# Embedding lookup, pairwise field dot products and a three-layer MLP

A Trainium2 kernel in raw Bass, and a series of changes to it. Each change is traced through the code, then its result is given.

For each tile of 128 samples, GpSimd gathers the rows of the unselected fields by indirect DMA into the `rows` ring, in quads of up to four rows; the PE transposes each quad, VectorE copies half 0 and ScalarE half 1 into `emb_t`. The selected tables stay in SBUF as `sel_high` plus `sel_low` and are looked up by one-hot matmuls, one job per table and pair of tiles. `gram` then forms all dot products between fields, which are copied out, spread and packed with the dense context, and pass through three matmul layers to `y`. Every order between engines comes from explicit semaphores: `rows_loaded` announces a gathered quad, `transposed` frees its ring slots, and `onehot_built`, `half_selected` and `sel_copied` pace the selection jobs.

## The inputs

The reference program's inputs, by name, type and shape:

~~~text
dense_ctx: float32 [2048, 16]
ids: int32 [2048, 32]
tbl_0: float32 [1000, 256]
tbl_1: float32 [1000, 256]
tbl_2: float32 [1250, 256]
tbl_3: float32 [1250, 256]
tbl_4: float32 [1000, 256]
tbl_5: float32 [1000, 256]
tbl_6: float32 [1000, 256]
tbl_7: float32 [1000, 256]
tbl_8: float32 [1000, 256]
tbl_9: float32 [12500, 256]
tbl_10: float32 [12500, 256]
tbl_11: float32 [1250, 256]
tbl_12: float32 [1250, 256]
tbl_13: float32 [1250, 256]
tbl_14: float32 [1250, 256]
tbl_15: float32 [1000, 256]
tbl_16: float32 [12500, 256]
tbl_17: float32 [1250, 256]
tbl_18: float32 [12500, 256]
tbl_19: float32 [1000, 256]
tbl_20: float32 [1000, 256]
tbl_21: float32 [1250, 256]
tbl_22: float32 [1000, 256]
tbl_23: float32 [1250, 256]
tbl_24: float32 [1000, 256]
tbl_25: float32 [12500, 256]
tbl_26: float32 [12500, 256]
tbl_27: float32 [1000, 256]
tbl_28: float32 [1250, 256]
tbl_29: float32 [12500, 256]
tbl_30: float32 [12500, 256]
tbl_31: float32 [1000, 256]
W_top1: float32 [512, 512]
b_top1: float32 [512]
W_top2: float32 [512, 256]
b_top2: float32 [256]
W_top3: float32 [256, 1]
~~~

## The kernel

This version passes the check below.

~~~python
import concourse.bass as bass
from concourse import mybir
from contextlib import ExitStack
P = 128
D_HALVES = 2
QUAD = 4
PAIR = 2
DMA = 16
SELECTED = (20, 22, 24, 27, 31)
SELECT_CHUNKS = 8
RING = 28
SPRAY = 16
TILED = 2
EARLY = 2
AHEAD = 4
def field_order(fields):
    return [f for f in range(fields) if f not in SELECTED] + list(SELECTED)
def squares(fields):
    first, side = 0, fields // 2
    while side:
        yield first, side
        first += fields // 2 * side
        side //= 2
def rows_of_w1(fields, features):
    order, rows = field_order(fields), []
    for _, side in squares(fields):
        for b in range(fields // 2 // side):
            for a in range(2 * b * side, (2 * b + 1) * side):
                for c in range((2 * b + 1) * side, (2 * b + 2) * side):
                    i, j = sorted((order[a], order[c]))
                    rows.append(i * (fields - 1) - i * (i - 1) // 2 + j - i - 1)
    return rows + list(range(len(rows), features))
def build(nc, dense_ctx, ids, ids_by_field, table_row_numbers, tables, w1, b1, w2, b2, w3, y):
    f32, i32, u32, f32r = mybir.dt.float32, mybir.dt.int32, mybir.dt.uint32, mybir.dt.float32r
    ALU, ACT = mybir.AluOpType, mybir.ActivationFunctionType
    batch, fields = ids.shape
    width = tables[0].shape[1]
    ctx_width = dense_ctx.shape[1]
    h1, h2 = w1.shape[1], w2.shape[1]
    pairs_of_fields = fields * (fields - 1) // 2
    features = pairs_of_fields + ctx_width
    tiles = batch // P
    groups = P // QUAD
    firsts = fields - 1
    bank_groups = 8
    fills = groups // bank_groups
    fills_each = fills // 2
    k1, m1, m2 = features // P, h1 // P, h2 // P
    assert width == D_HALVES * P and features == k1 * P and fields == groups == P // QUAD
    assert k1 == 4 and m1 == 4 and m2 == 2 and tiles % PAIR == 0 and fills == 4
    order = field_order(fields)
    n_sel = len(SELECTED)
    n_rows = fields - n_sel
    pair_cols = PAIR * P
    select_rows = tables[SELECTED[0]].shape[0] // SELECT_CHUNKS
    part = SELECT_CHUNKS // 2
    sprayed_rows = select_rows // SPRAY * SPRAY
    assert all(tables[f].shape[0] == SELECT_CHUNKS * select_rows for f in SELECTED) and select_rows <= P
    quads = -(-n_rows // QUAD)
    def places(k):
        return range(k * QUAD, min((k + 1) * QUAD, n_rows))
    quad_sems = RING // QUAD + 1
    every_quad = [(t, k) for t in range(tiles) for k in range(quads)]
    def slots(g):
        t, k = every_quad[g]
        return [(t * n_rows + place) % RING for place in places(k)]
    def quad_of_row(j):
        t, place = divmod(j, n_rows)
        return t * quads + place // QUAD
    def rows_landed(g):
        return sum(len(places(every_quad[i][1])) for i in range(g % quad_sems, g + 1, quad_sems))
    def jobs(t):
        p, at = (t + 1) // PAIR, range(0, EARLY) if t % PAIR else range(EARLY, n_sel)
        if t == 0:
            at = range(0, n_sel)
        return [(p, i) for i in at] if p < tiles // PAIR else []
    def job_number(p, i):
        return p * n_sel + i
    def jobs_in_bank(bank, p):
        return len(range(bank, (p + 1) * n_sel, 2))
    turns_at_start = quads + AHEAD
    turns_odd, turns_even = 6, 8
    def quad_turned(t, at):
        pairs_before, odd = divmod(t - 1, PAIR)
        g = turns_at_start + pairs_before * (turns_odd + turns_even) + odd * turns_odd + at
        return g if g < len(every_quad) else None
    with ExitStack() as ctx:
        def sbuf(name, shape, dt=f32):
            return ctx.enter_context(nc.sbuf_tensor(name, shape, dt))
        def psum(name, shape):
            return ctx.enter_context(nc.psum_tensor(name, shape, f32))
        def sem(name):
            return ctx.enter_context(nc.semaphore(name))
        ids_sb = sbuf("ids_sb", [P, tiles, fields], i32)
        rows = sbuf("rows", [P, RING, width])
        emb_t = [sbuf(f"emb_t{u}", [P, D_HALVES, P, fields]) for u in range(PAIR)]
        dots_sb = sbuf("dots", [P, firsts * groups])
        dots = dots_sb[:].rearrange("p (f g) -> p f g", g=groups)
        packed = dots_sb[:, 0:features]
        dots_t = sbuf("dots_t", [P, (fields + 1) * fields])
        feat_t = dots_t[:, 0:k1 * P].rearrange("p (k s) -> p k s", s=P)
        hid1_t = dots_t[:, k1 * P:(k1 + m1) * P].rearrange("p (k s) -> p k s", s=P)
        hid2_t = sbuf("hid2_t", [P, m2, P])
        y_sb = hid2_t[0:1, 0, :]
        ctx_sb = sbuf("ctx_sb", [P, tiles, ctx_width])
        w1_sb = sbuf("w1_sb", [P, k1, h1])
        w2_sb = sbuf("w2_sb", [P, m1, h2])
        w3_sb = sbuf("w3_sb", [P, m2])
        b1_sb = sbuf("b1_sb", [P, m1])
        b2_sb = sbuf("b2_sb", [P, m2])
        ident = sbuf("ident", [P, P])
        sel_high = sbuf("sel_high", [select_rows, n_sel, SELECT_CHUNKS, width], f32r)
        sel_at = -(-nc.sbuf_base // 32) * 32
        sel_low = sbuf("sel_low", [select_rows, n_sel, SELECT_CHUNKS, width], f32r)
        sel_raw = nc.alloc_sbuf_tensor_at("sel_raw", [select_rows, n_sel, SELECT_CHUNKS * width], f32, offset=sel_at)
        sel_ids = [sbuf(f"sel_ids{s}", [P, pair_cols], i32) for s in range(2)]
        onehot = sbuf("onehot", [select_rows, SELECT_CHUNKS, pair_cols], f32r)
        row_numbers = sbuf("row_numbers", [select_rows, SELECT_CHUNKS])
        tr_ps = [[psum(f"tr_ps{h}{b}", [P, QUAD, P]) for b in range(2)] for h in range(D_HALVES)]
        gram_ps = [psum(f"gram_ps{k}", [P, QUAD * P]) for k in range(2)]
        gram_out = [gram_ps[k][:, 0:bank_groups * TILED * firsts].rearrange("p (g n) -> p g n", g=bank_groups)
                    for k in range(2)]
        mlp_ps = gram_ps
        sel_ps = [psum(f"sel_ps{b}", [P, D_HALVES, pair_cols]) for b in range(2)]
        ids_loaded = [sem(f"ids_loaded{i}") for i in range(2)]
        rows_loaded = [sem(f"rows_loaded{r}") for r in range(quad_sems)]
        tables_loaded = [sem(f"tables_loaded{n}") for n in range(n_sel)]
        numbers_loaded = sem("numbers_loaded")
        tables_high = sem("tables_high")
        tables_split = sem("tables_split")
        sel_ids_loaded = [sem(f"sel_ids_loaded{s}") for s in range(2)]
        onehot_built = [sem(f"onehot_built{s}") for s in range(2)]
        half_selected = [sem(f"half_selected{s}") for s in range(2)]
        sel_copied = [[sem(f"sel_copied{b}{u}") for u in range(PAIR)] for b in range(2)]
        weights_loaded = sem("weights_loaded")
        ctx_loaded = sem("ctx_loaded")
        ident_filled = sem("ident_filled")
        ident_ready = sem("ident_ready")
        transposed = [sem(f"transposed{h}") for h in range(D_HALVES)]
        emb_copied = [sem(f"emb_copied{h}") for h in range(D_HALVES)]
        gram_done = [sem(f"gram_done{k}") for k in range(2)]
        dots_copied = [sem(f"dots_copied{k}") for k in range(2)]
        dots_spread = sem("dots_spread")
        packed_ready = [sem(f"packed_ready{k}") for k in range(2)]
        turned = [sem(f"turned{k}") for k in range(2)]
        feat_copied = [sem(f"feat_copied{k}") for k in range(2)]
        layer1_done = [sem(f"layer1_done{k}") for k in range(2)]
        hid1_copied = [sem(f"hid1_copied{k}") for k in range(2)]
        layer2_done = [sem(f"layer2_done{k}") for k in range(2)]
        hid2_copied = [sem(f"hid2_copied{k}") for k in range(2)]
        layer3_done = sem("layer3_done")
        y_copied = sem("y_copied")
        y_stored = sem("y_stored")
        def wait(eng, s, value):
            if value > 0:
                eng.wait_ge(s, value)
        block = ctx.enter_context(nc.Block())
        @block.sync
        def _(sp):
            def load_sel_ids(p, i):
                j = job_number(p, i)
                wait(sp, onehot_built[1], j - 1)
                f = SELECTED[i]
                sp.dma_start(sel_ids[j % 2][:], ids_by_field[f:f + 1, p * pair_cols:(p + 1) * pair_cols]
                             .to_broadcast([P, pair_cols])).then_inc(sel_ids_loaded[j % 2], DMA)
            def load_table(n):
                table = tables[SELECTED[n]].rearrange("(p c) w -> p (c w)", c=SELECT_CHUNKS)
                sp.dma_start(sel_raw[0:sprayed_rows, n, :], table[0:sprayed_rows, :]).then_inc(tables_loaded[n], DMA)
                sp.dma_start(sel_raw[sprayed_rows:select_rows, n, :], table[sprayed_rows:select_rows, :]
                             ).then_inc(tables_loaded[n], DMA)
            sp.dma_start(ids_sb[:, 0, :], ids[0:P, :]).then_inc(ids_loaded[0], DMA)
            sp.dma_start(ids_sb[:, 1:tiles, :], ids[P:batch, :].rearrange("(t p) f -> p t f", p=P)
                         ).then_inc(ids_loaded[1], DMA)
            sp.dma_start(row_numbers[:], table_row_numbers).then_inc(numbers_loaded, DMA)
            for job in jobs(0)[:2]:
                load_sel_ids(*job)
            load_table(0)
            for n in range(1, n_sel):
                sp.wait_ge(rows_loaded[(n - 1) % quad_sems], rows_landed(n - 1) * DMA)
                load_table(n)
            sp.dma_start(w1_sb[:], w1.rearrange("(k p) n -> p k n", p=P)).then_inc(weights_loaded, DMA)
            sp.dma_start(w2_sb[:], w2.rearrange("(k p) n -> p k n", p=P)).then_inc(weights_loaded, DMA)
            sp.dma_start(ctx_sb[:], dense_ctx.rearrange("(t p) n -> p t n", p=P)).then_inc(ctx_loaded, DMA)
            for job in jobs(0)[2:4]:
                load_sel_ids(*job)
            with nc.allow_non_contiguous_dma(reason="columns of a few hundred words, once"):
                sp.dma_start(w3_sb[:], w3.rearrange("(k p) o -> p (k o)", p=P)).then_inc(weights_loaded, DMA)
                sp.dma_start(b1_sb[:], b1.rearrange("(k p) -> p k", p=P)).then_inc(weights_loaded, DMA)
                sp.dma_start(b2_sb[:], b2.rearrange("(k p) -> p k", p=P)).then_inc(weights_loaded, DMA)
            for job in jobs(0)[4:]:
                load_sel_ids(*job)
            for job in jobs(1):
                load_sel_ids(*job)
            for t in range(1, tiles + 1):
                sooner = 2 if t % PAIR else 1
                for job in jobs(t + 1)[:sooner]:
                    load_sel_ids(*job)
                sp.wait_ge(y_copied, t)
                sp.dma_start(y[(t - 1) * P:t * P, :].rearrange("s o -> o s"), y_sb).then_inc(y_stored, DMA)
                for job in jobs(t + 1)[sooner:]:
                    load_sel_ids(*job)
            sp.wait_ge(y_stored, DMA * tiles)
        @block.gpsimd
        def _(pool):
            nc.gpsimd.memset(ident[:], 1.0).then_inc(ident_filled, 1)
            pool.wait_ge(ident_filled, 1)
            nc.gpsimd.affine_select(out=ident[:], in_=ident[:], compare_op=ALU.is_equal, fill=0.0, base=0,
                                    pattern=[[-1, P]], channel_multiplier=1).then_inc(ident_ready, 1)
            freed = 0
            for g, (t, k) in enumerate(every_quad):
                if k == 0 and t < 2:
                    pool.wait_ge(ids_loaded[t], DMA)
                for slot, place in zip(slots(g), places(k)):
                    j = t * n_rows + place - RING
                    if j >= 0 and quad_of_row(j) >= freed:
                        freed = quad_of_row(j) + 1
                        pool.wait_ge(transposed[1], freed)
                    f = order[place]
                    pool.indirect_dma_start(
                        out=rows[:, slot, :], out_offset=None, in_=tables[f],
                        in_offset=bass.IndirectOffsetOnAxis(ap=ids_sb[:, t, f:f + 1].bitcast(u32), axis=0),
                    ).then_inc(rows_loaded[g % quad_sems], DMA)
        @block.tensor
        def _(pe):
            def transpose(g, h):
                if g is None:
                    return
                if h == 0:
                    pe.wait_ge(rows_loaded[g % quad_sems], rows_landed(g) * DMA)
                wait(pe, emb_copied[h], g - 1)
                for j, slot in enumerate(slots(g)):
                    last = nc.tensor.transpose(tr_ps[h][g % 2][:, j, :], rows[:, slot, h * P:(h + 1) * P], ident[:])
                last.then_inc(transposed[h], 1)
            def gram(t, fill):
                u, k, turn_of_bank = t % PAIR, fill % 2, fill // 2
                if fill == 0:
                    for h in range(D_HALVES):
                        pe.wait_ge(emb_copied[h], (t + 1) * quads)
                    for b in range(2):
                        pe.wait_ge(sel_copied[b][u], jobs_in_bank(b, t // PAIR))
                if turn_of_bank:
                    pe.wait_ge(dots_copied[k], t * fills_each + turn_of_bank)
                elif k == 0:
                    wait(pe, y_copied, t)
                else:
                    wait(pe, hid2_copied[1], t)
                for g in range(bank_groups):
                    s = (fill * bank_groups + g) * QUAD
                    for h in range(D_HALVES):
                        for c in range(0, QUAD, TILED):
                            own = emb_t[u][:, h, s + c:s + c + TILED, :]
                            last = nc.tensor.matmul(gram_out[k][c * fields:(c + TILED) * fields, g, :],
                                                    own.rearrange("p s f -> p (s f)"), own[:, :, 0:firsts],
                                                    start=(h == 0), stop=(h == D_HALVES - 1))
                last.then_inc(gram_done[k], 1)
            def turn(t):
                for k in range(2):
                    pe.wait_ge(dots_copied[k], (t + 1) * fills_each)
                    pe.wait_ge(packed_ready[k], t + 1)
                for i in range(k1):
                    k, j = i * 2 // k1, i % (k1 // 2)
                    last = nc.tensor.transpose(mlp_ps[k][:, j * P:(j + 1) * P], packed[:, i * P:(i + 1) * P],
                                               ident[:])
                    if j == k1 // 2 - 1:
                        last.then_inc(turned[k], 1)
            def layer1(t):
                for k in range(2):
                    pe.wait_ge(feat_copied[k], t + 1)
                for m in range(m1):
                    k, at = m * 2 // m1, (m % (m1 // 2)) * P
                    for i in range(k1):
                        last = nc.tensor.matmul(mlp_ps[k][:, at:at + P], w1_sb[:, i, m * P:(m + 1) * P],
                                                feat_t[:, i, :], start=(i == 0), stop=(i == k1 - 1))
                    if m % (m1 // 2) == m1 // 2 - 1:
                        last.then_inc(layer1_done[k], 1)
            def layer2(t):
                for k in range(2):
                    pe.wait_ge(hid1_copied[k], t + 1)
                for m in range(m2):
                    for i in range(m1):
                        last = nc.tensor.matmul(mlp_ps[m][:, 0:P], w2_sb[:, i, m * P:(m + 1) * P],
                                                hid1_t[:, i, :], start=(i == 0), stop=(i == m1 - 1))
                    last.then_inc(layer2_done[m], 1)
            def layer3(t):
                for k in range(2):
                    pe.wait_ge(hid2_copied[k], t + 1)
                for i in range(m2):
                    last = nc.tensor.matmul(mlp_ps[0][0:1, 0:P], w3_sb[:, i:i + 1], hid2_t[:, i, :],
                                            start=(i == 0), stop=(i == m2 - 1))
                last.then_inc(layer3_done, 1)
            def select(job, h):
                if job is None:
                    return
                p, i = job
                j = job_number(p, i)
                if h == 0:
                    if p == 0:
                        pe.wait_ge(tables_split, i + 1)
                    for u in range(PAIR):
                        wait(pe, sel_copied[j % 2][u], j // 2)
                for half in range(2):
                    if h == 0:
                        pe.wait_ge(onehot_built[half], j + 1)
                    for c in range(half * part, (half + 1) * part):
                        for table in (sel_high, sel_low):
                            last = nc.tensor.matmul(sel_ps[j % 2][:, h, :], table[:, i, c, h * P:(h + 1) * P],
                                                    onehot[:, c, :], start=(c == 0 and table is sel_high),
                                                    stop=(c == SELECT_CHUNKS - 1 and table is sel_low))
                    if h == 1:
                        last.then_inc(half_selected[half], 1)
            def odd_period(t):
                early = (jobs(t) + [None] * EARLY)[:EARLY]
                def turning(at):
                    for h in range(D_HALVES):
                        transpose(quad_turned(t, at), h)
                gram(t - 1, 0)
                select(early[0], 0)
                turning(0)
                gram(t - 1, 1)
                select(early[0], 1)
                turning(1)
                gram(t - 1, 2)
                gram(t - 1, 3)
                turning(2)
                for h in range(D_HALVES):
                    select(early[1], h)
                turn(t - 1)
                turning(3)
                if t == 1:
                    pe.wait_ge(weights_loaded, 5 * DMA)
                layer1(t - 1)
                turning(4)
                layer2(t - 1)
                transpose(quad_turned(t, 5), 0)
                layer3(t - 1)
                transpose(quad_turned(t, 5), 1)
            def even_period(t):
                late = (jobs(t) + [None] * 4)[:4]
                def turning(at):
                    for h in range(D_HALVES):
                        transpose(quad_turned(t, at), h)
                gram(t - 1, 0)
                gram(t - 1, 1)
                turning(0)
                gram(t - 1, 2)
                gram(t - 1, 3)
                turning(1)
                for h in range(D_HALVES):
                    select(late[0], h)
                turn(t - 1)
                turning(2)
                layer1(t - 1)
                turning(3)
                layer2(t - 1)
                select(late[1], 0)
                layer3(t - 1)
                select(late[1], 1)
                turning(4)
                for h in range(D_HALVES):
                    select(late[2], h)
                turning(5)
                select(late[3], 0)
                turning(6)
                select(late[3], 1)
                turning(7)
            pe.wait_ge(ident_ready, 1)
            first_jobs = jobs(0)
            for g in range(turns_at_start):
                for h in range(D_HALVES):
                    transpose(g, h)
                for job in first_jobs[g - 2:g - 1] if g >= 2 else []:
                    for h in range(D_HALVES):
                        select(job, h)
            for t in range(1, tiles + 1, PAIR):
                odd_period(t)
                even_period(t + 1)
        def emb_copy(eng, h, copy, g):
            if g is None:
                return
            (t, k) = every_quad[g]
            at = places(k)
            eng.wait_ge(transposed[h], g + 1)
            copy(emb_t[t % PAIR][:, h, :, at[0]:at[-1] + 1].rearrange("p (g s) f -> p f s g", s=QUAD),
                 tr_ps[h][g % 2][:, 0:len(at), :].rearrange("p f (s g) -> p f s g", s=QUAD)
                 ).then_inc(emb_copied[h], 1)
        def sel_copy(copy, job, u):
            p, i = job
            j = job_number(p, i)
            copy(emb_t[u][:, :, :, n_rows + i].rearrange("p h (g s) -> p h s g", s=QUAD),
                 sel_ps[j % 2][:, :, u * P:(u + 1) * P].rearrange("p h (s g) -> p h s g", s=QUAD)
                 ).then_inc(sel_copied[j % 2][u], 1)
        def dots_copy(eng, k, copy, t, turn_of_bank):
            fill = 2 * turn_of_bank + k
            eng.wait_ge(gram_done[k], t * fills_each + turn_of_bank + 1)
            for s in range(QUAD):
                own, at = slice(s * fields, (s + 1) * fields), s % TILED * firsts
                last = copy(dots[own, :, fill * bank_groups:(fill + 1) * bank_groups].rearrange("p f g -> p g f"),
                            gram_out[k][own, :, at:at + firsts])
            last.then_inc(dots_copied[k], 1)
        def pack_copy(who, copy, t):
            if who == 0:
                copy(packed[:, pairs_of_fields:], ctx_sb[:, t, :])
            for first, side in squares(fields):
                if (side == fields // 2) == (who == 1):
                    count = fields // 2 // side
                    seen = dots_t[:].rearrange("p (b x) -> p b x", b=count)[:, :, 0:side * fields]
                    seen = seen.rearrange("p b (i j) -> p b i j", j=fields)[:, :, :, side:2 * side]
                    to = packed[:, first:first + count * side * side]
                    last = copy(to.rearrange("p (b i j) -> p b i j", b=count, j=side), seen)
            last.then_inc(packed_ready[who], 1)
        def turn_copy(eng, k, copy, t):
            eng.wait_ge(turned[k], t + 1)
            half = slice(k * k1 // 2, (k + 1) * k1 // 2)
            copy(feat_t[:, half, :], mlp_ps[k][:, 0:k1 // 2 * P].rearrange("p (k s) -> p k s", s=P)
                 ).then_inc(feat_copied[k], 1)
        def layer1_copy(eng, k, bias_relu, t):
            eng.wait_ge(layer1_done[k], t + 1)
            for j in range(m1 // 2):
                m = k * m1 // 2 + j
                last = bias_relu(hid1_t[:, m, :], mlp_ps[k][:, j * P:(j + 1) * P], b1_sb[:, m:m + 1])
            last.then_inc(hid1_copied[k], 1)
        def layer2_copy(eng, k, bias_relu, t):
            eng.wait_ge(layer2_done[k], t + 1)
            if k == 0:
                wait(eng, y_stored, t * DMA)
            bias_relu(hid2_t[:, k, :], mlp_ps[k][:, 0:P], b2_sb[:, k:k + 1]).then_inc(hid2_copied[k], 1)
        @block.vector
        def _(dve):
            copy = nc.vector.tensor_copy
            def bias_relu(out, x, bias):
                return nc.vector.tensor_scalar(out, x, bias, 0.0, ALU.add, ALU.max)
            def split_table(n):
                dve.wait_ge(tables_high, n + 1)
                nc.vector.tensor_tensor(sel_low[:, n].rearrange("p c w -> p (c w)"), sel_raw[:, n, :],
                                        sel_high[:, n].rearrange("p c w -> p (c w)").bitcast(f32), ALU.subtract
                                        ).then_inc(tables_split, 1)
            def build_onehot(job, half):
                if job is None:
                    return
                j = job_number(*job)
                if half == 0:
                    if j == 0:
                        dve.wait_ge(numbers_loaded, DMA)
                    dve.wait_ge(sel_ids_loaded[j % 2], (j // 2 + 1) * DMA)
                wait(dve, half_selected[half], j)
                for c in range(part):
                    at = half * part + c
                    last = nc.vector.tensor_scalar(onehot[:, at, :], sel_ids[j % 2][0:select_rows, :],
                                                   row_numbers[:, at:at + 1], None, ALU.is_equal)
                last.then_inc(onehot_built[half], 1)
            def spread(t):
                for k in range(2):
                    dve.wait_ge(dots_copied[k], (t + 1) * fills_each)
                nc.vector.transpose(dots_t[:, 0:firsts * fields], dots_sb[:]).then_inc(dots_spread, 1)
            def y_copy(t):
                dve.wait_ge(layer3_done, t + 1)
                copy(y_sb, mlp_ps[0][0:1, 0:P]).then_inc(y_copied, 1)
            def turn_dots(t):
                spread(t)
                dve.wait_ge(dots_spread, t + 1)
                pack_copy(0, copy, t)
            def odd_period(t):
                early = (jobs(t) + [None] * EARLY)[:EARLY]
                next_late = (jobs(t + 1) + [None])[0]
                def emb(at):
                    emb_copy(dve, 0, copy, quad_turned(t, at))
                dots_copy(dve, 0, copy, t - 1, 0)
                emb(0)
                build_onehot(early[1], 0)
                build_onehot(early[1], 1)
                emb(1)
                dots_copy(dve, 0, copy, t - 1, 1)
                emb(2)
                turn_dots(t - 1)
                turn_copy(dve, 0, copy, t - 1)
                emb(3)
                layer1_copy(dve, 0, bias_relu, t - 1)
                build_onehot(next_late, 0)
                emb(4)
                layer2_copy(dve, 0, bias_relu, t - 1)
                build_onehot(next_late, 1)
                emb(5)
                y_copy(t - 1)
            def even_period(t):
                late = (jobs(t) + [None] * 4)[:4]
                next_early = (jobs(t + 1) + [None])[0]
                def emb(at):
                    emb_copy(dve, 0, copy, quad_turned(t, at))
                after = [late[i + 1] if late[i + 1:] and late[i + 1] else next_early if late[i] else None
                         for i in range(4)]
                dots_copy(dve, 0, copy, t - 1, 0)
                emb(0)
                dots_copy(dve, 0, copy, t - 1, 1)
                for job in jobs(t - 1):
                    dve.wait_ge(gram_done[1], t * fills_each)
                    sel_copy(copy, job, 1)
                emb(1)
                turn_dots(t - 1)
                turn_copy(dve, 0, copy, t - 1)
                emb(2)
                build_onehot(after[0], 0)
                layer1_copy(dve, 0, bias_relu, t - 1)
                build_onehot(after[0], 1)
                emb(3)
                layer2_copy(dve, 0, bias_relu, t - 1)
                y_copy(t - 1)
                build_onehot(after[1], 0)
                build_onehot(after[1], 1)
                emb(4)
                build_onehot(after[2], 0)
                build_onehot(after[2], 1)
                emb(5)
                emb(6)
                build_onehot(after[3], 0)
                build_onehot(after[3], 1)
                emb(7)
            first_jobs = jobs(0)
            for half in range(2):
                build_onehot(first_jobs[0], half)
            next_jobs = first_jobs[1:] + jobs(1)[:1]
            for g in range(turns_at_start):
                emb_copy(dve, 0, copy, g)
                if 1 <= g <= n_sel:
                    split_table(g - 1)
                for job in next_jobs[g - 2:g - 1] if g >= 2 else []:
                    for half in range(2):
                        build_onehot(job, half)
            dve.wait_ge(weights_loaded, 5 * DMA)
            dve.wait_ge(ctx_loaded, DMA)
            for t in range(1, tiles + 1, PAIR):
                odd_period(t)
                even_period(t + 1)
        @block.scalar
        def _(act):
            copy = nc.scalar.copy
            def bias_relu(out, x, bias):
                return nc.scalar.activation(out, x, ACT.Relu, bias=bias)
            def high_table(n):
                act.wait_ge(tables_loaded[n], 2 * DMA)
                copy(sel_high[:, n].rearrange("p c w -> p (c w)"), sel_raw[:, n, :]).then_inc(tables_high, 1)
            def copy_selected(t, job):
                if job is None:
                    return
                act.wait_ge(half_selected[1], job_number(*job) + 1)
                for u in range(1 if t % PAIR else PAIR):
                    sel_copy(copy, job, u)
            def turn_dots(t):
                act.wait_ge(dots_spread, t + 1)
                pack_copy(1, copy, t)
            def odd_period(t):
                early = (jobs(t) + [None] * EARLY)[:EARLY]
                def emb(at):
                    emb_copy(act, 1, copy, quad_turned(t, at))
                emb(0)
                dots_copy(act, 1, copy, t - 1, 0)
                emb(1)
                dots_copy(act, 1, copy, t - 1, 1)
                emb(2)
                if early[0]:
                    act.wait_ge(gram_done[0], t * fills_each)
                copy_selected(t, early[0])
                turn_dots(t - 1)
                turn_copy(act, 1, copy, t - 1)
                copy_selected(t, early[1])
                emb(3)
                layer1_copy(act, 1, bias_relu, t - 1)
                emb(4)
                layer2_copy(act, 1, bias_relu, t - 1)
                emb(5)
            def even_period(t):
                late = (jobs(t) + [None] * 4)[:4]
                def emb(at):
                    emb_copy(act, 1, copy, quad_turned(t, at))
                dots_copy(act, 1, copy, t - 1, 0)
                emb(0)
                dots_copy(act, 1, copy, t - 1, 1)
                emb(1)
                turn_dots(t - 1)
                turn_copy(act, 1, copy, t - 1)
                copy_selected(t, late[0])
                emb(2)
                layer1_copy(act, 1, bias_relu, t - 1)
                emb(3)
                layer2_copy(act, 1, bias_relu, t - 1)
                copy_selected(t, late[1])
                emb(4)
                emb(5)
                copy_selected(t, late[2])
                emb(6)
                copy_selected(t, late[3])
                emb(7)
            for g in range(turns_at_start):
                if g < n_sel:
                    high_table(g)
                emb_copy(act, 1, copy, g)
                if 2 <= g < 2 + n_sel:
                    copy_selected(0, jobs(0)[g - 2])
            act.wait_ge(weights_loaded, 5 * DMA)
            for t in range(1, tiles + 1, PAIR):
                odd_period(t)
                even_period(t + 1)
def kernel(**inputs):
    import numpy as np
    import concourse.bacc as bacc
    from concourse.bass_utils import run_bass_kernel_spmd
    nc = bacc.Bacc("TRN2", target_bir_lowering=False, num_devices=1)
    arrays, aps = {}, {}
    for name, a in list(inputs.items()):
        a = np.ascontiguousarray(a)
        inputs[name] = a
    inputs["ids_by_field"] = np.ascontiguousarray(inputs["ids"].T)
    rows = inputs[f"tbl_{SELECTED[0]}"].shape[0] // SELECT_CHUNKS
    numbers = np.arange(rows * SELECT_CHUNKS, dtype=np.float32)
    inputs["table_row_numbers"] = numbers.reshape(rows, SELECT_CHUNKS)
    inputs["W_top1"] = inputs["W_top1"][rows_of_w1(inputs["ids"].shape[1], inputs["W_top1"].shape[0])]
    for name, a in inputs.items():
        arrays[f"in_{name}"] = a
        aps[name] = nc.dram_tensor(f"in_{name}", a.shape, mybir.dt.from_np(a.dtype), kind="ExternalInput").ap()
    batch, fields = inputs["ids"].shape
    y = nc.dram_tensor("out_y", (batch, 1), mybir.dt.float32, kind="ExternalOutput").ap()
    build(nc, aps["dense_ctx"], aps["ids"], aps["ids_by_field"], aps["table_row_numbers"],
          [aps[f"tbl_{f}"] for f in range(fields)],
          aps["W_top1"], aps["b_top1"], aps["W_top2"], aps["b_top2"], aps["W_top3"], y)
    r = run_bass_kernel_spmd(nc, [arrays], core_ids=[0])
    return r.results[0]["out_y"]
~~~

## The check

Each version is built for the chip and then run in the instruction-level simulator with its race detector on. The run must end, and the outputs must be finite and agree with the reference within bounds. A version can fail by a data race (a PSUM bank conflict among them), a semaphore race, a deadlock, NaN or inf, wrong values, a read of memory that it has not written, or a refusal by the build. The simulator fills memory that was never written with NaN and refuses most reads of bytes that still belong to an earlier tile.

## Change 1, to the kernel above

This one passes the check and is taken as given; a later change starts from it.

~~~diff
--- before.py
+++ after.py
@@ -6,9 +6,9 @@
 QUAD = 4
 PAIR = 2
 DMA = 16
-SELECTED = (20, 22, 24, 27, 31)
+SELECTED = (19, 20, 22, 24, 27, 31)
 SELECT_CHUNKS = 8
-RING = 28
+RING = 13
 SPRAY = 16
 TILED = 2
 EARLY = 2
@@ -219,14 +219,14 @@
                     pool.indirect_dma_start(
                         out=rows[:, slot, :], out_offset=None, in_=tables[f],
                         in_offset=bass.IndirectOffsetOnAxis(ap=ids_sb[:, t, f:f + 1].bitcast(u32), axis=0),
-                    ).then_inc(rows_loaded[g % quad_sems], DMA)
+                    ).then_inc(rows_loaded[g % 4], DMA)
         @block.tensor
         def _(pe):
             def transpose(g, h):
                 if g is None:
                     return
                 if h == 0:
-                    pe.wait_ge(rows_loaded[g % quad_sems], rows_landed(g) * DMA)
+                    pe.wait_ge(rows_loaded[g % 4], rows_landed(g) * DMA)
                 wait(pe, emb_copied[h], g - 1)
                 for j, slot in enumerate(slots(g)):
                     last = nc.tensor.transpose(tr_ps[h][g % 2][:, j, :], rows[:, slot, h * P:(h + 1) * P], ident[:])
~~~

## Change 2, to the kernel above

~~~diff
--- before.py
+++ after.py
@@ -6,9 +6,9 @@
 QUAD = 4
 PAIR = 2
 DMA = 16
-SELECTED = (20, 22, 24, 27, 31)
+SELECTED = (19, 20, 22, 24, 27, 31)
 SELECT_CHUNKS = 8
-RING = 28
+RING = 13
 SPRAY = 16
 TILED = 2
 EARLY = 2
@@ -123,7 +123,7 @@
         mlp_ps = gram_ps
         sel_ps = [psum(f"sel_ps{b}", [P, D_HALVES, pair_cols]) for b in range(2)]
         ids_loaded = [sem(f"ids_loaded{i}") for i in range(2)]
-        rows_loaded = [sem(f"rows_loaded{r}") for r in range(quad_sems)]
+        rows_loaded = [sem(f"rows_loaded{r}") for r in range(4)]
         tables_loaded = [sem(f"tables_loaded{n}") for n in range(n_sel)]
         numbers_loaded = sem("numbers_loaded")
         tables_high = sem("tables_high")
@@ -176,7 +176,7 @@
                 load_sel_ids(*job)
             load_table(0)
             for n in range(1, n_sel):
-                sp.wait_ge(rows_loaded[(n - 1) % quad_sems], rows_landed(n - 1) * DMA)
+                sp.wait_ge(rows_loaded[(n - 1) % 4], rows_landed(n - 1) * DMA)
                 load_table(n)
             sp.dma_start(w1_sb[:], w1.rearrange("(k p) n -> p k n", p=P)).then_inc(weights_loaded, DMA)
             sp.dma_start(w2_sb[:], w2.rearrange("(k p) n -> p k n", p=P)).then_inc(weights_loaded, DMA)
~~~

The change selects six tables instead of five, shrinks `RING` to 13, and uses a literal 4 for the length of `rows_loaded` and for the sync engine's index into it. Two things are to be checked: whether every `g % quad_sems` index falls inside `rows_loaded` and matches the sync engine's, and whether the larger `sel_high` and `sel_low` fit in SBUF beside the smaller `rows`.

The gather and `transpose` index `rows_loaded` by `g % quad_sems`, and `quad_sems` is 13 // 4 + 1 = 4, so the indices 0 to 3 all fall inside `range(4)`. The sync engine's loop has n from 1 to 5 and takes 0, 1, 2, 3, 0. Its last target is `rows_landed(4)`, quads 0 and 4, eight gathers or 128, on the semaphore where those two quads post. Quad 4 needs `transposed[1]` at 2, and the PE transposes quads 0 and 1 before any `select`, so this wait is met. From row 13 on the pool waits until the quad of the row 13 places earlier is transposed, so quad 4 posts after quad 0 is transposed, quad 8 after quad 4, and no later quad helps to meet a target.

One table takes 8 * 256 * 4 = 8192 bytes per partition in each of `sel_high` and `sel_low`; the sixth adds 16384, and `sel_raw` lies over `sel_low`. `rows` loses 15 slots of 1024 bytes, 15360. All tensors now take 209472 bytes plus 192 per tile for `ids_sb` and `ctx_sb`. The Trainium skill's page "SBUF — State Buffer" leaves about 208 KiB, about 212,800 bytes. The remaining about 3,300 hold the shares of the sixteen tiles, 3072.

Verdict: it passes the check.

Result: the version passed the check.

## Change 3, to the kernel above

~~~diff
--- before.py
+++ after.py
@@ -6,9 +6,9 @@
 QUAD = 4
 PAIR = 2
 DMA = 16
-SELECTED = (20, 22, 24, 27, 31)
+SELECTED = (19, 20, 22, 24, 27, 31)
 SELECT_CHUNKS = 8
-RING = 28
+RING = 13
 SPRAY = 16
 TILED = 2
 EARLY = 2
@@ -68,7 +68,7 @@
         t, place = divmod(j, n_rows)
         return t * quads + place // QUAD
     def rows_landed(g):
-        return sum(len(places(every_quad[i][1])) for i in range(g % quad_sems, g + 1, quad_sems))
+        return sum(len(places(every_quad[i][1])) for i in range(g % 4, g + 1, 4))
     def jobs(t):
         p, at = (t + 1) // PAIR, range(0, EARLY) if t % PAIR else range(EARLY, n_sel)
         if t == 0:
~~~

The change selects a sixth table, sets `RING` to 13, and makes `rows_landed` sum over every fourth quad by a literal 4. Two things are to be checked: whether that sum equals the gathers posted on `rows_loaded[g % quad_sems]` through quad `g`, and whether the six jobs per pair fit the slots that `odd_period` and `even_period` give to `select` and `build_onehot`.

`RING` at 13 makes `quad_sems` 13 // 4 + 1 = 4, so the gathers of quad `g` post on the same semaphore as every fourth quad before it. Quad 6 holds two rows: `rows_landed(6)` adds quads 2 and 6, 4 + 2 = 6, and six gathers have posted 96 there. Quad 10 adds four more, 160. The first gather of quad `g + 4` reuses a slot of quad `g` and stands behind the pool's wait for `transposed[1]` at `g + 1`, so no later quad helps to meet a target.

`jobs` gives two jobs for odd `t` and `range(2, 6)`, four, for even `t` above 0, until the pairs run out. `early` has two places and `late` four, and `after` builds `late[1]`, `late[2]`, `late[3]` and then `next_early`. `next_late` builds `late[0]` in the odd period. At the start, job `i` is selected at turn `i + 2`, turns 2 to 7 of eleven, and `split_table(i)` runs at turn `i + 1`. Each of the six jobs has one build and one selection.

Verdict: it passes the check.

Result: the version passed the check.

## Change 4, on top of change 1

~~~diff
--- before.py
+++ after.py
@@ -6,9 +6,9 @@
 QUAD = 4
 PAIR = 2
 DMA = 16
-SELECTED = (19, 20, 22, 24, 27, 31)
+SELECTED = (20, 22, 24, 27, 31)
 SELECT_CHUNKS = 8
-RING = 13
+RING = 28
 SPRAY = 16
 TILED = 2
 EARLY = 2
~~~

The change returns `SELECTED` to five tables and `RING` to 28, keeping the literal 4 in the `rows_loaded` index of the gather and of `transpose`. Two things are to be checked: whether `rows_landed(g)` counts every gather posted on `rows_loaded[g % 4]` through quad `g`, and whether quad `g + 4` posts on that semaphore only after the wait for quad `g` has passed.

With five selected tables `n_rows` is 27, and `RING` 28 makes `quad_sems` 8. `rows_landed` strides by 8, while the gather and `transpose` use `g % 4`. Quads 0 and 4 both post on `rows_loaded[0]`, 64 each, yet `rows_landed(0)` and `rows_landed(4)` are both 4, a target of 64. The count for quad 4 leaves out quad 0.

Quad 4 gathers rows 16 to 19; less 28 they are negative, so the pool takes no `transposed[1]` wait and all eight gathers can be in flight together. Before `load_table(1)` the sync engine waits for `rows_loaded[0]` at 64, which completions of quad 4 can help to reach. The Trainium skill's page "DMA: Bandwidth & Descriptors" describes this failure for two DMAs sharing a semaphore. The PE's wait for quad 0 has the same target and then reads `rows`, so a chip could transpose rows that have not landed.

The short target for quad 4 is a second fault. It is met later: job 1's `select` precedes that transpose and needs table 1, loaded behind the sync engine's wait.

Verdict: it fails with a semaphore race.

Result: the version failed with a semaphore race.

~~~text
SemaphoreRace: SP (I-61) waits for semaphore $102 rows_loaded0 >= 64, which can be met by Pool (I-195) (incremented it to 16), Pool (I-198) (incremented it to 32), Pool (I-201) (incremented it to 48), Pool (I-204) (incremented it to 64) and also by Pool (I-204) (incremented it to 64), Pool (I-243) (incremented it to 80), Pool (I-246) (incremented it to 96), Pool (I-249) (incremented it to 112): on hardware the wait may pass after either.
~~~
